# A change to a kernel

A Trainium2 kernel in Tile. Each change is traced through the code before it is run; then its result is given, and at the end why.

## The inputs

From the reference program:

~~~python
kernel_name = 'mk_conv_preact_d4_conv_nhwc128_35ac63'
~~~

The reference program's inputs, by name, type and shape:

~~~text
x: float32 [4, 56, 56, 128]
L0_conv_wq: float32 [128, 128]
L0_conv_bq: float32 [128]
L0_conv_wk: float32 [128, 128]
L0_conv_bk: float32 [128]
L0_conv_wv: float32 [128, 128]
L0_conv_bv: float32 [128]
L0_conv_wo: float32 [128, 128]
L0_conv_bo: float32 [128]
L0_conv_w1: float32 [128, 512]
L0_conv_b1: float32 [512]
L0_conv_w2: float32 [512, 128]
L0_conv_b2: float32 [128]
L0_conv_g1: float32 [128]
L0_conv_be1: float32 [128]
L0_conv_g2: float32 [128]
L0_conv_be2: float32 [128]
L1_conv_We: float32 [128, 256]
L1_conv_be: float32 [128]
L1_conv_Wn: float32 [128, 256]
L1_conv_bn: float32 [128]
L2_conv_wK: float32 [2, 1, 32, 16, 16, 2]
L2_conv_wKs: float32 [32, 1]
L2_conv_bKs: float32 [32]
L2_conv_wQ: float32 [2, 1, 32, 16, 16, 2]
L2_conv_wQs: float32 [32, 1]
L2_conv_bQs: float32 [32]
L2_conv_wV: float32 [2, 1, 32, 16, 16, 2]
L2_conv_wVs: float32 [32, 1]
L2_conv_bVs: float32 [32]
L2_conv_wP: float32 [2, 32, 1, 32, 32, 2]
L2_conv_wPs: float32 [1, 32]
L2_conv_bPs: float32 [1]
L2_conv_wM0: float32 [2, 1, 1, 32, 32, 2]
L2_conv_wM0s: float32 [1, 1]
L2_conv_bM0s: float32 [1]
L2_conv_wM1: float32 [2, 1, 1, 32, 32, 2]
L2_conv_wM1s: float32 [1, 1]
L2_conv_bM1s: float32 [1]
L2_conv_norm_g: float32 [6]
L2_conv_norm_b: float32 [6]
L3_conv_W: float32 [128, 128, 3, 1]
L3_conv_b: float32 [128]
~~~

## The kernel

This version passes the check below. Parts that the changes do not touch are left out, as marked.

~~~python
import functools
import math
from contextlib import ExitStack
import numpy as np
import concourse.bacc as bacc
import concourse.bass as bass
import concourse.tile as tile
from concourse import mybir
from concourse.bass_utils import run_bass_kernel_spmd
F32 = mybir.dt.float32
AF = mybir.ActivationFunctionType
ALU = mybir.AluOpType
AX = mybir.AxisListType
PSUM = bass.MemoryType.PSUM
DRAM = bass.MemoryType.DRAM
P = 128
B = 4
HH = 56
TOK = HH * HH
NB = 448
NBLK = TOK // NB
# ... lines 22 to 26 left out
def bc(ap, axis, n):
    ap = ap.unsqueeze(axis)
    shape = list(ap.shape)
    shape[axis] = n
    return ap.to_broadcast(shape)
# ... lines 32 to 71 left out
def load_pack(k, pool, name, pack, owners):
    ap, places = pack
    t = pool.tile(list(ap.shape), F32, name="t_" + name)
    k.nc.sync.dma_start(t, ap)
    for n, shape, c in places:
        v = t[:shape[0], c:c + math.prod(shape[1:])]
        if len(shape) > 2:
            dims = ["d%d" % i for i in range(1, len(shape))]
            v = v.rearrange("p (%s) -> p %s" % (" ".join(dims), " ".join(dims)), **dict(zip(dims, shape[1:])))
        for prefix, owner in owners:
            if n.startswith(prefix):
                setattr(owner, n[len(prefix):], v)
def make_consts(k, pool):
# ... lines 85 to 87 left out
    k.ones = pool.tile([P, P], F32, name="c_ones")
# ... lines 89 to 97 left out
def l0_host(i):
# ... lines 99 to 104 left out
    for n in "qk":
        wt = np.zeros((P, 2, P), f)
# ... lines 107 to 129 left out
def group_norm_stats(k, pool, psum, xt, tag):
# ... lines 131 to 136 left out
    ps = psum.tile([P, 512], F32, tag="mm", name="gn_ps")
    nc.tensor.matmul(ps[:, 0:1], k.g4, mv[:, 0:1], start=True, stop=True)
    mr = pool.tile([P, 2], F32, tag=tag + "mr", name="gn_mr")
# ... lines 140 to 151 left out
def layer_norm(k, pool, psum, src, dst, g, be):
    nc = k.nc
    for j0 in range(0, NBLK, 4):
# ... lines 155 to 157 left out
        for q, j in enumerate(js):
# ... lines 159 to 161 left out
            sq = pool.tile([P, NB], F32, tag="sq", name="ln_sq", bufs=2)
# ... lines 163 to 174 left out
        k.nc.scalar.activation(out, ps, AF.Identity, bias=bias)
# ... lines 176 to 182 left out
def window_attention(k, w, xw, xf):
    nc, tc = k.nc, k.tc
    scale = 1.0 / math.sqrt(32.0)
    with ExitStack() as es:
        big = es.enter_context(tc.tile_pool(name="w_big", bufs=1))
        wk = es.enter_context(tc.tile_pool(name="w_wk", bufs=2))
        ps_s = es.enter_context(tc.tile_pool(name="w_ps_s", bufs=1, space=PSUM))
        psum = es.enter_context(tc.tile_pool(name="w_ps", bufs=2, space=PSUM))
        mr = group_norm_stats(k, wk, psum, xw, "g")
# ... lines 192 to 248 left out
def fast_windows(k, w, xw, xf, mr, beside, Q, K, V, h1, inverse):
    nc, tc = k.nc, k.tc
    scale = 1.0 / math.sqrt(32.0)
    heads = [slice(32 * h, 32 * h + 32) for h in range(4)]
    halves = [slice(0, 64), slice(64, P)]
    N = 8 * WIN
# ... lines 255 to 258 left out
    with ExitStack() as es:
        big = es.enter_context(tc.tile_pool(name="w_big", bufs=1))
        wk = es.enter_context(tc.tile_pool(name="w_wk", bufs=2))
        psum = es.enter_context(tc.tile_pool(name="w_ps", bufs=2, space=PSUM))
# ... lines 263 to 279 left out
        outs, columns, squares, roots, chunk = {}, {}, {}, {}, 0
# ... lines 281 to 311 left out
        def score(g):
# ... lines 313 to 320 left out
            nc.scalar.activation(pT[:, :16 * WIN].rearrange("p (a n) -> p a n", a=2), ss[:, :, :8 * WIN], AF.Exp,
                                 scale=scale, bias=k.wkeys)
        def value(g):
            xg, kT, qd, vd, pT = fixed[g % BUFS]
            o = wk.tile([P, 2, 2, 4, 32], F32, name="w_o", bufs=3)
            for a in range(2):
# ... lines 327 to 335 left out
                nc.vector.tensor_mul(o[:, a].rearrange("p b h d -> p h b d"), po[:, :, :, 0:32], bc(rec, 3, 32))
            outs[g] = o
        def turn(g):
            o = outs.pop(g)
# ... lines 340 to 349 left out
        def output(g):
            pf = bank()
            nc.tensor.matmul(pf[:, :N], w.wo, columns.pop(g).rearrange("p a q b t -> p (a q b t)"), start=True, stop=True)
            evac(k, 1 if late else g, xf[:, g * N:(g + 1) * N], pf[:, :N], w.bvo)
        def central(g):
            pc = bank()
            nc.tensor.matmul(pc[:, :N], k.centre, xf[:, group(g)], start=True, stop=True)
            squares[g] = wk.tile([P, N], F32, name="w_sq")
            nc.scalar.activation(squares[g], pc[:, :N], AF.Square)
            copy(k, late, h1[:, group(g)], pc[:, :N])
        def variance(g):
# ... lines 361 to 364 left out
            nc.tensor.matmul(var[32 * q:32 * q + 32, :N], k.ones_c[:, 0:32], squares.pop(g), start=True, stop=True)
        def root(i):
            nc.scalar.activation(inverse[:, i, :], roots[i][:, :N], AF.Sqrt, scale=1024.0, bias=eps)
# ... lines 368 to 370 left out
        def divide(g):
            q = g % HALF
            pr = bank()
            rows = slice(32 * q, 32 * q + 32)
            nc.tensor.matmul(pr[:, :N], k.ones[rows, :], inverse[rows, g // HALF, :], start=True, stop=True)
            nc.vector.tensor_mul(h1[:, group(g)], h1[:, group(g)], pr[:, :N])
        def attended(g):
            nonlocal chunk
            b = group(g)
            for dst, wt, bias in ((Q, w.fq, w.fbq), (K, w.fk, w.fbk)):
                pm = bank()
                nc.tensor.matmul(pm[:, :N], wt, h1[:, b], start=True, stop=True)
                nc.scalar.activation(dst[:, b], pm[:, :N], AF.Identity, bias=bias)
            while chunk < 25 and (g == NG - 1 or chunk * P + 4 * P <= b.stop):
                pm = bank()
                m = min(4, 25 - chunk)
                for i in range(m):
                    c = chunk + i
                    for o in halves if c == 24 else (slice(0, P),):
                        nc.tensor.matmul(pm[o, i * P:(i + 1) * P], h1[:, c * P:min(c * P + P, TOK)], w.fv,
# ... lines 391 to 393 left out
        steps = beside(bank)
        root_next = False
        def step(root):
            nonlocal root_next
            if root or not root_next:
                root_next = next(steps, None) == "root"
# ... lines 400 to 416 left out
        while not root_next and next(steps, "end") not in ("root", "end"):
            pass
# ... lines 419 to 422 left out
        for _ in steps:
            pass
# ... lines 425 to 428 left out
    def use(banks):
        source.append(banks)
        return finish, len(rest)
    return use
def global_attention(k, w, xf):
    nc, tc = k.nc, k.tc
    scale = 1.0 / math.sqrt(32.0)
    with ExitStack() as es:
        big = es.enter_context(tc.tile_pool(name="a_big", bufs=1))
        wk = es.enter_context(tc.tile_pool(name="a_wk", bufs=3))
        psum = es.enter_context(tc.tile_pool(name="a_ps", bufs=2, space=PSUM))
        h1 = big.tile([P, TOK], F32, tag="h1", name="a_h1")
        layer_norm(k, wk, psum, xf, h1, w.g1, w.be1)
        qa = big.tile([P, 2, 2, TOK], F32, name="a_qa")
        ka = big.tile([P, 2, TOK], F32, name="a_ka")
        for i in range(2):
            nc.gpsimd.memset(qa[64 - 64 * i:128 - 64 * i, :, i, :], 0.0)
        for j in range(NBLK):
            for p in range(2):
# ... lines 448 to 452 left out
                for i in range(2):
                    o = slice(64 * i, 64 * i + 64)
# ... lines 455 to 463 left out
        oT = big.tile([P, TOK], F32, tag="h1", name="a_oT")
        mx7 = big.tile([KC, NKC, 2, NBLK], F32, name="a_mx7")
        for p in range(2):
            rows = slice(0, 97)
            for c in range(NKC):
                cs = slice(c * KC, (c + 1) * KC)
                for j in range(NBLK):
                    for i in range(2):
                        pm = psum.tile([P, 512], F32, tag="mm", name="a_p1")
                        nc.tensor.matmul(pm[:KC, :NB], qa[rows, p, i, cs], ka[rows, p, blk(j)], start=True, stop=True)
                        nc.vector.tensor_reduce(mx7[:, c, i, j:j + 1], pm[:KC, :NB], AX.X, ALU.max)
            mx = wk.tile([KC, NKC, 2], F32, name="a_mx")
            nc.vector.tensor_reduce(mx, mx7, AX.X, ALU.max)
            for j in range(NBLK):
# ... lines 478 to 484 left out
            for j in range(NBLK):
                po = psum.tile([P, 512], F32, tag="acc", name="a_po")
                for c in range(NKC):
                    cs = slice(c * KC, (c + 1) * KC)
# ... lines 489 to 492 left out
                    nc.scalar.activation(pT, ss[:, :, :NB], AF.Exp, scale=scale)
# ... lines 494 to 497 left out
                for i in range(2):
                    d = slice(64 * i + 32, 64 * i + 64)
                    nc.vector.reciprocal(rec[d], po[d, :NB])
                    o = slice(64 * p + 32 * i, 64 * p + 32 * i + 32)
                    nc.vector.tensor_mul(oT[o, blk(j)], po[64 * i:64 * i + 32, :NB], rec[d])
                    nc.scalar.activation(oT[o, blk(j)], oT[o, blk(j)], AF.Identity, bias=w.bv[o])
        for j in range(NBLK):
# ... lines 505 to 510 left out
WHOLE = slice(0, NB)
# ... lines 512 to 514 left out
def fast_layer(k, w, xw, xf, x1, st, beside, mr):
    nc, tc = k.nc, k.tc
    scale = 1.0 / math.sqrt(32.0)
    heads = [slice(32 * h, 32 * h + 32) for h in range(4)]
    half = (slice(0, 64), slice(64, 128))
    with ExitStack() as es:
        big = es.enter_context(tc.tile_pool(name="f_big", bufs=1))
        qT = big.tile([P, TOK], F32, name="f_qT")
        kT = big.tile([P, TOK], F32, name="f_kT")
        va = big.tile([P, 25, P], F32, name="f_va")
        oT = big.tile([P, TOK], F32, name="f_oT")
        inverse = big.tile([P, 2, 8 * WIN], F32, name="f_inverse")
        use = fast_windows(k, w, xw, xf, mr, beside, qT, kT, va, oT, inverse)
        ring = es.enter_context(tc.tile_pool(name="f_ring", bufs=1)).tile([P, RING, NB], F32, name="f_ring")
        wk = es.enter_context(tc.tile_pool(name="f_wk", bufs=2))
        pm = es.enter_context(tc.tile_pool(name="f_ps", bufs=1, space=PSUM)).tile([P, 8, 512], F32, name="f_pm")
# ... lines 531 to 533 left out
        blocks = [Env() for _ in range(NBLK)]
        queue, ready = [], []
        def by_ones(j):
            return LAST_ONES if j == NBLK - 1 else BY_ONES
# ... lines 538 to 564 left out
        def value(j, c, part):
            e = blocks[j]
            e.po = pm[:, 7, :]
            for h in range(4):
                o = half[h % 2] if c == 24 else slice(0, P)
# ... lines 570 to 575 left out
        def values(room):
            while ready and room > 0:
                j, c, part = ready.pop(0)
                if room == 1 and part == WHOLE:
                    part = slice(0, NB // 2)
                    ready.insert(0, (j, c, slice(NB // 2, NB)))
# ... lines 582 to 584 left out
        def remainder(j):
            ss = bank(0)
            for h in range(4):
                nc.tensor.matmul(ss[half[h % 2], h // 2, :NB], kT[heads[h], 24 * P:TOK], qT[heads[h], blk(j)],
                                 start=True, stop=True)
            blocks[j].p24 = wk.tile([P, 2, NB], F32, name="f_p24")
            nc.scalar.activation(blocks[j].p24, ss[:, 0:2, :NB], AF.Exp, scale=scale)
        def finish(j, left=None):
            e = blocks[j]
            pd = bank(j < NBLK - 1)
            for n, p in enumerate([e.acc] + [slots(j, c) for c in by_ones(j)]):
                for h in range(4):
                    nc.tensor.matmul(pd[heads[h], 0, :NB], k.ones[:, 0:32], p[:, h, :], start=(n == 0), stop=False)
# ... lines 598 to 600 left out
            for h in range(4):
                o = half[h % 2]
                nc.tensor.matmul(pd[heads[h], 0, :NB], k.ones[o, 0:32], e.p24[o, h // 2, :], start=False, stop=True)
# ... lines 604 to 612 left out
            if j == NBLK - 1:
# ... lines 614 to 617 left out
        def centre(i, n):
            pc = pm[:, n, :NB]
            nc.tensor.matmul(pc, k.centre, xf[:, blk(i)], start=True, stop=True)
            nc.scalar.activation(qT[:, blk(i)], pc, AF.Square)
            nc.scalar.copy(oT[:, blk(i)], pc)
        def deviation(i0, m, n):
# ... lines 624 to 627 left out
            nc.scalar.activation(r, pm[:32 * m, n, :NB], AF.Sqrt, scale=1024.0, bias=eps[:32 * m])
            nc.vector.reciprocal(r, r)
        def divide(i0, m, n):
            for q in range(m):
                rows = slice(32 * q, 32 * q + 32)
                nc.tensor.matmul(pm[:, n + q, :NB], k.ones[rows, :], kT[rows, blk(i0)], start=True, stop=True)
# ... lines 634 to 636 left out
        N = 8 * WIN
        parts = [slice(wi * N, (wi + 1) * N) for wi in range(8)]
        made = {}
        def hidden(wi):
            hT = made[wi] = ring[:, 4 * (wi % 2):4 * (wi % 2) + 4, :N]
            for f in range(4):
                nc.tensor.matmul(pm[:, f, :N], w.f1[:, f * P:(f + 1) * P], oT[:, parts[wi]], start=True, stop=True)
                nc.scalar.activation(hT[:, f, :], pm[:, f, :N], AF.Gelu, bias=w.fb1[:, f:f + 1])
# ... lines 645 to 652 left out
        def result(wi):
            ts, hT = parts[wi], made.pop(wi)
# ... lines 655 to 673 left out
        with tc.manual_schedule(engines={mybir.EngineType.PE, mybir.EngineType.Activation, mybir.EngineType.DVE}):
            t, special, n_bank = 0, 0, 0
            def scores(n):
# ... lines 677 to 685 left out
                nc.scalar.activation(ring[:, slot:slot + m, :], ss[:, :m, :NB], AF.Exp, scale=scale)
                for q in range(t // 4, (t + m) // 4):
                    queue.append((*divmod(q, 24), WHOLE))
# ... lines 689 to 702 left out
            while t < 96 * NBLK:
# ... lines 704 to 709 left out
                if special < NBLK and t >= 96 * special + 7 and (not special or hasattr(blocks[special - 1], "raw")):
# ... lines 711 to 715 left out
                    if not j:
                        ready.append((0, 24, WHOLE))
                    else:
                        started = hasattr(blocks[j], "po")
                        finish(j - 1, j if started else None)
                        if not started:
                            ready.append((j, 24, WHOLE))
            last = NBLK - 1
# ... lines 724 to 726 left out
                values(4)
            copied = finish(last)
            divide(0, 4, 4)
            copied()
            centre(4, 2)
            hidden(0)
            hidden(1)
            result(0)
            nc.tensor.matmul(pm[:, 5, :NB], w.wo, oT[:, blk(last)], start=True, stop=True)
            output(last, pm[:, 5, :NB])
            centre(5, 6)
            hidden(2)
            centre(6, 7)
            result(1)
            deviation(4, 3, 5)
            hidden(3)
            result(2)
            divide(4, 3, 5)
            for wi in range(3, 8):
                if wi < 7:
                    hidden(wi + 1)
                result(wi)
# ... lines 749 to 756 stand in the diff
        for f in range(4):
# ... lines 758 to 765 stand in the diff
            setattr(w, n, f)
        w.fb1 = pool.tile([P, 4], F32, name="w_fb1")
        nc.vector.tensor_add(w.fb1, ps[:, 4:8], w.b1)
# ... lines 769 to 774 stand in the diff
    for j in range(NBLK):
        nc.vector.bn_stats(st[:, j, :], x[:, blk(j)])
        yield
    mv = wk.tile([P, 2], F32, name="i_mv")
    nc.vector.bn_aggr(mv, st.rearrange("p a b -> p (a b)"))
    ps = psum.tile([P, 512], F32, tag="mm", name="i_ps")
    nc.tensor.matmul(ps[:, 0:1], k.g4, mv[:, 0:1], start=True, stop=True)
    yield
    mr = k.mr[:, b, :]
    t = wk.tile([P, 2], F32, name="i_t")
    nc.vector.tensor_copy(mr[:, 0:1], ps[:, 0:1])
    nc.vector.tensor_sub(t[:, 0:1], mv[:, 0:1], mr[:, 0:1])
    nc.vector.scalar_tensor_tensor(t[:, 0:1], t[:, 0:1], t[:, 0:1], mv[:, 1:2], ALU.mult, ALU.add)
    nc.tensor.matmul(ps[:, 1:2], k.g4, t[:, 0:1], start=True, stop=True)
    nc.scalar.activation(t[:, 1:2], ps[:, 1:2], AF.Sqrt, bias=k.eps)
    yield
# ... lines 791 to 807 stand in the diff
            q = n % 4
            if q == 0:
# ... lines 810 to 848 stand in the diff
            nc.tensor.matmul(ps[:, layer, i, 1, :], bias, k.ident, start=not layer, stop=True)
    yield
# ... lines 851 to 857 stand in the diff
        norm = wk.tile([1, 2, 2, 4], F32, name="z_norm%d" % layer, bufs=1)
        both, limit = bounds[layer]
        nc.vector.tensor_reduce(norm, both.rearrange("p i a (h d) -> p i a h d", h=4), AX.X, ALU.add)
        bounds[layer] = norm, limit
    yield
def scores_are_small(k, bounds, pool, wk):
    nc = k.nc
    most = wk.tile([1, 2, 4], F32, name="z_most", bufs=1)
    for layer, (norm, limit) in enumerate(bounds):
        if not layer:
            nc.vector.tensor_scalar_mul(norm[:, :, 0, :], norm[:, :, 0, :], k.longest)
        nc.scalar.activation(norm, norm, AF.Sqrt)
        nc.vector.tensor_add(norm[:, :, 0, :], norm[:, :, 0, :], norm[:, :, 1, :])
        nc.vector.scalar_tensor_tensor(most[:, layer, :], norm[:, 0, 0, :], 1.0 / limit, norm[:, 1, 0, :],
                                       ALU.mult, ALU.mult)
    top = wk.tile([1, 1], F32, name="z_top1", bufs=1)
    nc.vector.tensor_reduce(top, most.rearrange("p a h -> p (a h)"), AX.X, ALU.max)
    k.small = pool.tile([1, 1], mybir.dt.int32, name="z_small")
    nc.vector.tensor_scalar(k.small, top, math.sqrt(32.0), None, ALU.is_lt)
    return nc.values_load(k.small[0:1, 0:1], min_val=0, max_val=1)
def mlp(k, w, xf, xw, x1, st):
    nc, tc = k.nc, k.tc
    N = 8 * WIN
    with ExitStack() as es:
        big = es.enter_context(tc.tile_pool(name="m_big", bufs=1))
        wk = es.enter_context(tc.tile_pool(name="m_wk", bufs=2))
        psum = es.enter_context(tc.tile_pool(name="m_ps", bufs=2, space=PSUM))
        y = big.tile([P, TOK], F32, name="m_y")
        parts = [slice(wi * N, (wi + 1) * N) for wi in range(8)]
        def hidden(ts):
            hT = wk.tile([P, 4, N], F32, name="m_hT")
            for f in range(4):
                ph = psum.tile([P, 512], F32, tag="mm", name="m_ph", bufs=4)
                nc.tensor.matmul(ph[:, :N], w.f1[:, f * P:(f + 1) * P], y[:, ts], start=True, stop=True)
                nc.scalar.activation(hT[:, f, :], ph[:, :N], AF.Gelu, bias=w.fb1[:, f:f + 1])
# ... lines 893 to 895 left out
        squares, roots = {}, {}
        root = wk.tile([P, 1], F32, name="m_root")
        nc.scalar.activation(root, k.eps, AF.Sqrt)
        def central(wi):
# ... lines 900 to 902 left out
            squares[wi] = wk.tile([P, N], F32, name="m_sq", bufs=3)
            if wi < 4:
                nc.scalar.activation(squares[wi], pc[:, :N], AF.Square)
                nc.vector.tensor_copy(yb, pc[:, :N])
            else:
                nc.scalar.copy(yb, pc[:, :N])
                nc.gpsimd.tensor_mul(squares[wi], yb, yb)
        def deviation(wi):
            pv = psum.tile([P, 512], F32, tag="v", name="m_pv")
            nc.tensor.matmul(pv[:, :N], k.ones_c, squares.pop(wi), start=True, stop=True)
            roots[wi] = wk.tile([P, N], F32, name="m_r", bufs=8)
            nc.scalar.activation(roots[wi], pv[:, :N], AF.Sqrt, bias=k.eps)
        def divide(wi):
            if wi < 8:
                r = roots.pop(wi)
# ... lines 918 to 938 left out
        ahead = hidden(parts[0])
        for wi, ts in enumerate(parts):
            hT = ahead
            if wi < 7:
                ahead = hidden(parts[wi + 1])
# ... lines 944 to 965 left out
def edge_layer(k, w, x1, st):
# ... lines 967 to 969 left out
    quarters = [slice(32 * q, 32 * q + 32) for q in range(4)]
    with ExitStack() as es:
        big = es.enter_context(tc.tile_pool(name="e_big", bufs=1))
        wk = es.enter_context(tc.tile_pool(name="e_wk", bufs=2))
        psum = es.enter_context(tc.tile_pool(name="e_ps", bufs=1, space=PSUM))
        def bank():
            return psum.tile([P, 512], F32, tag="mm", name="e_mm")
        xg = big.tile([P, TOK], F32, name="e_xg")
        shift = wk.tile([P, 1], F32, name="e_shift", bufs=1)
        ready = {}
        def normed(j):
            if j < 2:
                apply_norm(k, xg[:, blk(j)], xf[:, blk(j)], mr)
            elif j < NBLK:
                nc.scalar.activation(xg[:, blk(j)], xf[:, blk(j)], AF.Identity, bias=shift, scale=mr[:, 1:2])
        def project(j):
            if j >= NBLK:
# ... lines 987 to 989 left out
            def first(r):
                nc.tensor.matmul(pa[r][:, :NB], w.W1[:, r, :], xg[:, blk(j)], start=True, stop=True)
            first(0)
# ... lines 993 to 997 left out
            for r in range(1, 4):
                first(r)
# ... lines 1000 to 1002 left out
        def evacuate(j, part):
            if j >= NBLK:
                return
            pc, pa, c, a = ready[j]
            for r in range(2 * part, 2 * part + 2):
                nc.scalar.activation(a[:, r, :], pa[r][:, :NB], AF.Identity, bias=w.be[:, r:r + 1])
                if r == 0:
                    nc.scalar.copy(c.rearrange("p r l m -> p (r l m)"), pc[:, :NB])
            if part == 1:
                nc.scalar.activation(xf[:, blk(j)], xf[:, blk(j)], AF.Identity, bias=w.bn)
        def terms(j, m, t, r0, r1, e):
            pc, _, c, a = ready[j]
            if e == "d":
                c = pc[:, :NB].rearrange("p (r l m) -> p r l m", r=4, l=8)
            cm = bc(c[:, r0:r1, :, m], 3, HH)
# ... lines 1018 to 1038 left out
        with tc.manual_schedule(engines={mybir.EngineType.PE, mybir.EngineType.Activation, mybir.EngineType.DVE}):
            idle = psum.tile([P, 512], F32, tag="e_pc", name="e_idle", bufs=2)
            def fill(n):
                for _ in range(n):
                    nc.tensor.matmul(idle[:, :3 * P], k.ident, bc(k.ones, 1, 3), start=True, stop=True)
            mr = group_norm_factors(k, wk, bank, st, fill)
            nc.vector.tensor_scalar(shift, mr[:, 0:1], mr[:, 1:2], -1.0, ALU.mult, ALU.mult)
# ... lines 1046 to 1052 left out
            for j in range(NBLK):
                end = j == NBLK - 1
# ... lines 1055 to 1059 left out
                for e in turns:
                    ms.append(at[e])
# ... lines 1062 to 1069 left out
                for g, e in enumerate(turns):
# ... lines 1071 to 1096 left out
                    if g == 11:
                        for r in range(4):
                            nc.tensor.matmul(acc[quarters[r], :NB].rearrange("p (l n) -> p l n", l=8), w.S[:, 1, :],
                                             bc(rest[:, r, :], 2, HH), start=False, stop=False)
                        if end:
                            po = begun(j)
                    if g == 8:
                        if ns:
                            nc.vector.tensor_reduce(rest[:, 0:2], ready[j][2][:, 0:2, :, 0:nd + 1], AX.X, ALU.add)
                        nc.vector.tensor_reduce(rest[:, 2 if ns else 0:4], ready[j][2][:, 2 if ns else 0:4, :, 0:nd], AX.X, ALU.add)
# ... lines 1107 to 1112 left out
            finish(NBLK - 1, output(*last, po))
def edge_weights(k, w, pool):
    for n, t in (("nW2", w.W2), ("nbn", w.bn)):
        r = pool.tile(list(t.shape), F32, name="e_" + n)
        k.nc.vector.tensor_scalar_mul(r, t, -1.0)
        setattr(w, n, r)
# ... lines 1119 to 1134 left out
def l2_constants():
# ... lines 1136 to 1140 left out
    def fh(freqs, scale):
# ... lines 1142 to 1145 left out
        return np.stack([np.stack(x, 1), np.stack(ix, 1)], 1) * scale
# ... lines 1147 to 1255 left out
def normed_images(k, w, st, b, wk, bank, xp, xad, xat):
    nc = k.nc
    def tiny(name):
        return wk.tile([P, HH], F32, name="s_" + name, bufs=1)
# ... lines 1260 to 1268 left out
    ps = bank()
    nc.tensor.matmul(ps[:, 0:1], k.g4, mv[:, 0:1], start=True, stop=True)
    yield
    mr = wk.tile([P, 2], F32, name="s_mr", bufs=1)
    t1 = wk.tile([P, 1], F32, name="s_t1", bufs=1)
    nc.vector.tensor_copy(mr[:, 0:1], ps[:, 0:1])
    nc.vector.tensor_sub(t1, mv[:, 0:1], mr[:, 0:1])
    nc.vector.scalar_tensor_tensor(t1, t1, t1, mv[:, 1:2], ALU.mult, ALU.add)
    yield
    ps = bank()
# ... lines 1279 to 1283 left out
    mean, sq, d = tiny("mean"), tiny("sq"), tiny("d")
# ... lines 1285 to 1292 left out
    nc.scalar.activation(t1, var, AF.Sqrt, bias=k.eps)
# ... lines 1294 to 1300 left out
    ps = bank()
# ... lines 1302 to 1309 left out
    ps = bank()
# ... lines 1311 to 1321 left out
    nc.scalar.activation(d, d, AF.Sqrt, bias=k.eps)
# ... lines 1323 to 1329 left out
    wk, psum = pools
# ... lines 1331 to 1333 left out
        ps = psum.tile([P, 512], F32, tag="row", name="s_pr")
# ... lines 1335 to 1344 left out
    wk, psum = pools
    o = slice(64 * (b % 2), 64 * (b % 2) + 64)
    for c0, c1, v in C_BLOCKS_S:
        ps = psum.tile([P, 512], F32, tag="acc", bufs=4, name="s_ps")
# ... lines 1349 to 1358 left out
        ps = psum.tile([P, 512], F32, tag="acc", bufs=4, name="s_pr2")
# ... lines 1360 to 1369 left out
        ps = psum.tile([P, 512], F32, tag="acc", bufs=4, name="s_px")
# ... lines 1371 to 1375 left out
def spectra(k, w, st, xat, images):
# ... lines 1377 to 1380 left out
    with ExitStack() as es:
        wk = es.enter_context(tc.tile_pool(name="s_wk", bufs=2))
        psum = es.enter_context(tc.tile_pool(name="s_ps", bufs=3, space=PSUM))
        tiny = es.enter_context(tc.tile_pool(name="s_pt", bufs=1, space=PSUM))
# ... lines 1385 to 1388 left out
        first = [first_transform(k, st, b, (wk, psum), st.x1 if b == B - 1 else images(b), zs) for b in range(B)]
        idle = tiny.tile([P, 512], F32, name="s_pt")
        def fill(n):
            for _ in range(n):
                nc.tensor.matmul(idle[:, :3 * P], k.ident, bc(k.ones, 1, 3), start=True, stop=True)
# ... lines 1394 to 1466 left out
def attention_weights(k, I, w, st):
    nc, tc = k.nc, k.tc
    g, g4 = st.g, st.g4
    with ExitStack() as es:
        big = es.enter_context(tc.tile_pool(name="q_big", bufs=1))
        wk = es.enter_context(tc.tile_pool(name="q_wk", bufs=2))
        psum = es.enter_context(tc.tile_pool(name="q_ps", bufs=2, space=PSUM))
# ... lines 1474 to 1494 left out
        def make(bp, c, n, b2):
# ... lines 1496 to 1499 left out
            if b2 is not None:
                if not odd:
                    odd.append(psum.tile([P, 2, B, HH], F32, tag="p", name="q_odd", bufs=1))
# ... lines 1503 to 1510 left out
        def product(bp, c, n, b2):
            u = made.pop((bp, c, n, b2))
            first, last = (c, n) == (0, 0), (c, n) == (15, 1)
# ... lines 1514 to 1536 left out
        def softmax(bp, bank, less, scale, ends=((0, 1),)):
# ... lines 1538 to 1561 left out
        between = [skips(0), skips(1)]
        ahead = 4
        for item in seq[:ahead]:
            make(*item)
        for n, item in enumerate(seq):
# ... lines 1567 to 1569 left out
            if item[1:3] == (15, 1):
                for i in range(2):
                    collect(item[0], i)
                if item[0] == 0:
                    make(1, 1, 0, None)
                    make(1, 1, 1, None)
                    between.append(softmax(0, lambda: psum.tile([P, 4, P], F32, tag="t", name="q_pt", bufs=1),
# ... lines 1577 to 1579 left out
        for steps in between:
# ... lines 1581 to 1583 left out
def attend(k, I, w, st, dd, xat, xm, softmax, beside, psum):
    nc, tc = k.nc, k.tc
    with ExitStack() as es:
        mk = es.enter_context(tc.tile_pool(name="x_wk", bufs=1))
        wk = es.enter_context(tc.tile_pool(name="u_wk", bufs=2))
# ... lines 1589 to 1626 left out
        first = (((0, 1, "p"), (1, 2, "d"), (5, 2, "p"), (3, 2, "d"), (7, 1, "d")),
                 ((0, 2, "d"), (2, 2, "d"), (6, 2, "p"), (4, 2, "d")))
        steps = {(0, 11): (softmax,), (0, 9): (softmax,), (0, 8): (softmax,), (0, 6): (softmax,), (0, 4): (softmax,),
# ... lines 1630 to 1674 left out
def mix_images(k, I, w, st, wk, bank, xat, xm):
# ... lines 1676 to 1679 left out
    def load(u):
        if u < len(parts):
            bp, w0 = parts[u]
# ... lines 1683 to 1728 left out
    for u, (bp, w0) in enumerate(parts):
# ... lines 1730 to 1747 left out
        nc.scalar.activation(out, x, AF.Identity, scale=f)
    def plus(out, x, y):
        nc.scalar.activation(out, x, AF.Identity, bias=y)
# ... lines 1751 to 1786 left out
    def add(self, engine, cost, run, after=(), takes=(), gives=(), lag=0.0, table=None):
        op = Env()
        op.engine, op.cost, op.run, op.after, op.lag, op.table = engine, cost, run, list(after), lag, table
# ... lines 1790 to 1809 left out
def half_sample(k, w, st, plan, b, half, whole, pools, rows, x2d, xm):
    nc = k.nc
    wk, bank, banks = pools.wk, pools.bank, pools.banks
# ... lines 1813 to 1821 left out
        return wk.tile(shape, F32, tag=tag, name="o_" + tag, bufs=plan.buffers.get(tag, 6))
    def slots(x, i):
        return x.rearrange("p (g s) h -> p s g h", s=4)[:, 2 * i:2 * i + 2]
    def op(engine, cost, after=(), takes=(), gives=(), **kw):
# ... lines 1826 to 1856 left out
    def over_w(src, after, gives=()):
# ... lines 1858 to 1870 left out
    def weighted(m, after, z, y, dc=None):
# ... lines 1872 to 1913 left out
    def root(name, src, after, bias):
        @op("ACT", 0.3, after, table="sqrt")
        def run():
            nc.scalar.activation(V[name], V[src], AF.Sqrt, bias=bias)
# ... lines 1918 to 1936 left out
    def scaled(pv, f, gain, after, d, y):
        @op("DVE", 1.2, after, (), [d, y])
        def run():
            for gs, p in by_group(V[pv]):
                nc.vector.scalar_tensor_tensor(V.v[:, gs], p, gain, bc(V[f][:, gs], 2, 112), ALU.mult, ALU.mult)
        return run
    def squares(src, after, sq):
        ops = []
        for i in range(2):
            def run(i=i):
                if i == 0:
                    V.sq = tile_of([P, T, HH], "sq")
                nc.scalar.activation(slots(V.sq, i), slots(V[src], i), AF.Square)
            ops.append(plan.add("ACT", 0.86, run, [after[i]] + ops, [sq] if i == 0 else []))
# ... lines 1951 to 1970 left out
    for i in range(2):
        def add(i=i):
            nc.vector.tensor_add(slots(V.att[:, :, :HH], i), slots(V.a, i), V.c[i])
        adds.append(plan.add("DVE", 0.97, add, [c, clear, load_a], (), [ds[i]]))
    sq = buf("sq")
    V.att_ = None
    def squares_of_att(i):
        if i == 0:
            V.sq = tile_of([P, T, HH], "sq")
        nc.scalar.activation(slots(V.sq, i), slots(V.att[:, :, :HH], i), AF.Square)
    sqs = []
    for i in range(2):
        sqs.append(plan.add("ACT", 0.86, lambda i=i: squares_of_att(i), [adds[i]] + sqs, [sq] if i == 0 else []))
    w1, z1, z = over_w("att", adds)
    var = sums("s1", k.ones_px, "sq", HH, sqs, [sq])
# ... lines 1986 to 1988 left out
    def roots():
        V.r = tile_of([P, 2, G], "r")
        nc.scalar.activation(V.r[:, 0], V.s1, AF.Sqrt, bias=k.eps)
        nc.scalar.activation(V.r[:, 1], V.s1, AF.Sqrt, bias=w.eps2, scale=w.c1)
# ... lines 1993 to 1998 left out
    var = sums("f", k.ones[:112], "t1", 32, [square], [t1])
# ... lines 2000 to 2004 left out
    def skip():
        nc.gpsimd.tensor_mul(V.a, V.att[:, :, :HH], bc(V.fs, 2, HH))
# ... lines 2007 to 2012 left out
    for i in range(2):
        def add2(i=i):
            nc.vector.tensor_add(slots(V.a, i), slots(V.a, i), V.c[i])
        adds2.append(plan.add("DVE", 0.97, add2, [c, skip], (), [ds[i]]))
    clear = padded("g", tg, [inv])
    gelus = []
    for i in range(2):
        def gelu(i=i):
            nc.scalar.activation(slots(V.g[:, :, :HH], i), slots(V.a, i), AF.Gelu, bias=w.bg)
        gelus.append(plan.add("ACT", 0.95, gelu, [adds2[i], clear] + gelus, table="gelu"))
# ... lines 2023 to 2037 left out
    def constant():
        nc.scalar.activation(xh(), xh(), AF.Identity, bias=w.bo)
    @op("POOL", 2.8, [skip, w1] + sqs)
    def normed():
        nc.gpsimd.tensor_mul(V.att[:, :, :HH], V.att[:, :, :HH], bc(V.f1, 2, HH))
# ... lines 2043 to 2048 left out
    var = sums("q", k.ones[:112], "t1", 32, [square], [t1])
# ... lines 2050 to 2064 left out
    def less_mean():
        nc.gpsimd.tensor_add(V.v[:, :, :HH], V.v[:, :, :HH], bc(V.dcs, 2, HH))
# ... lines 2067 to 2069 left out
    for i in range(2):
# ... lines 2071 to 2074 left out
        adds3.append(plan.add("DVE", 1.24, add3, [c, w2], (), [ds[i]] + ([tg] if i else [])))
    sq = buf("sq")
    sqs = squares("a", adds3, sq)
    var = sums("r5", k.ones_px, "sq", HH, sqs, [sq])
# ... lines 2079 to 2084 left out
    for i in range(2):
        def last(i=i):
            ts = slice(14 * i, 14 * i + 14)
            nc.gpsimd.tensor_mul(V.a[:, ts], V.a[:, ts], bc(V.f5[:, ts], 2, HH))
# ... lines 2089 to 2095 left out
        whole.done.append(plan.add("DVE", 1.1, stats, [p]))
    @op("DVE", 1.77, whole.done[-2:])
    def sums_a():
        nc.vector.tensor_reduce(whole.nl[:, t0:t0 + T], xh(), AX.X, ALU.add)
    @op("DVE", 3.0, whole.done[-2:])
    def sums_l():
        nc.vector.tensor_reduce(whole.na[:, half], xh().rearrange("p l a -> p a l"), AX.X, ALU.add)
    whole.sums = (whole.sums if half else []) + [sums_a, sums_l]
def last_layer(k, w, plan, b, whole, pools, out):
    nc = k.nc
    wk, bank, banks = pools.wk, pools.bank, pools.banks
# ... lines 2107 to 2112 left out
        return wk.tile(shape, F32, tag=tag, name="o_" + tag, bufs=plan.buffers.get(tag, 2))
    def op(engine, cost, after=(), takes=(), gives=(), **kw):
# ... lines 2115 to 2124 left out
        V.ps = bank()
# ... lines 2126 to 2138 left out
    def root():
        nc.scalar.activation(V.r, V.pv[:, 0:1], AF.Sqrt, bias=k.eps)
    @op("DVE", 1.0, [root])
    def scale():
# ... lines 2143 to 2153 left out
    @op("DVE", 1.2, [scale, over_l], (), [b3])
# ... lines 2155 to 2169 left out
        V.ps = ps = bank()
# ... lines 2171 to 2180 left out
    for i, (j, n) in enumerate(pieces):
        d, o = buf("d"), buf("o")
        def spread(i=i, j=j, n=n):
            V["o%d" % i] = x = tile_of([P, 16, HH], "o")[:, :n]
            nc.gpsimd.tensor_add(x, bc(V.s12[:, 0, j:j + n], 2, HH), bc(V.s12[:, 1, :], 1, n))
        def convolve(i=i, j=j, n=n):
            V["d%d" % i] = pd = banks()
# ... lines 2188 to 2201 left out
        p2 = plan.add("PE", 0.3 * n, convolve, [scale] + whole.done, [d])
        whole.convolve.append(p2)
# ... lines 2204 to 2206 left out
def attended_rows(k, st, plan, bp, pools):
# ... lines 2208 to 2210 left out
    rows.y, rows.ops, first = {}, [], []
    rows.of = {}
    units = [(2 * bp + b2, half) for b2 in range(2) for half in range(2)]
    for c0 in range(0, 32, 8):
# ... lines 2215 to 2217 left out
        def turn(c0=c0, L=L):
# ... lines 2219 to 2221 left out
            L.pt = pools.banks().rearrange("p i (c t) -> p (i c) t", c=4)
            for c in range(8):
                nc.tensor.transpose(L.pt[:112, c, :], st.y[:, bp, c0 + c].rearrange("p i r -> p (i r)"), k.ident)
        p = plan.add("PE", 1.8, turn, first, [d] + ([("y0", u) for u in units] if c0 == 0 else []))
        first = first or [p]
        for b, half in units:
# ... lines 2228 to 2231 left out
            rows.ops.append(plan.add("DVE" if dve else "ACT", 0.4, copy_rows, [p], (), [d]))
            rows.of.setdefault((b, half), []).append(rows.ops[-1])
# ... lines 2234 to 2265 left out
def outputs(k, w, st, ys, x2d, xm, out, psum):
    tc = k.tc
    with ExitStack() as es:
        pools = Env()
        pools.wk = es.enter_context(tc.tile_pool(name="o_wk", bufs=2))
# ... lines 2271 to 2273 left out
        def banks():
# ... lines 2275 to 2277 left out
        pools.bank, pools.banks = bank, banks
        def x_pool():
            if not opened:
                ys.close()
                opened.append(es.enter_context(tc.tile_pool(name="o_x", bufs=3, side="right")))
# ... lines 2283 to 2286 left out
        plan = Plan(a=4, t=5, y0=4, y=3, z=2, t0=2, t1=2, v=3, sq=1, x=3, o=3, b=2, d=3)
# ... lines 2288 to 2290 left out
        wholes = [Env() for _ in range(B)]
# ... lines 2292 to 2295 left out
        for b, op in ((1, wholes[3].spread[0]), (2, wholes[3].factors)):
            for p in wholes[b].convolve:
                p.after.append(op)
        plan.issue([int(n) for n in OUTPUT_ORDER.split()])
def group_norm_factors(k, pool, bank, st, fill):
# ... lines 2301 to 2303 left out
    ps = bank()
    fill(2)
    nc.tensor.matmul(ps[:, 0:1], k.g4, mv[:, 0:1], start=True, stop=True)
    fill(1)
    mr = pool.tile([P, 2], F32, tag="mr", name="gf_mr")
    nc.vector.tensor_copy(mr[:, 0:1], ps[:, 0:1])
    t = pool.tile([P, 1], F32, tag="gt", name="gf_t")
    nc.vector.tensor_sub(t, mv[:, 0:1], mr[:, 0:1])
    nc.vector.tensor_mul(t, t, t)
    nc.vector.tensor_add(t, t, mv[:, 1:2])
    ps = bank()
    nc.tensor.matmul(ps[:, 0:1], k.g4, t, start=True, stop=True)
    fill(1)
    nc.scalar.activation(t, ps[:, 0:1], AF.Sqrt, bias=k.eps)
    nc.vector.reciprocal(mr[:, 1:2], t)
    return mr
def l3_host(i):
    return {"w3_W": i["L3_conv_W"][:, :, :, 0].transpose(1, 2, 0), "w3_b": i["L3_conv_b"].reshape(P, 1)}
def build(k, packs, I, out):
    nc, tc = k.nc, k.tc
    with ExitStack() as es:
        cp = es.enter_context(tc.tile_pool(name="const", bufs=1))
        dp = es.enter_context(tc.tile_pool(name="dram", bufs=1, space=DRAM))
        x2d = dp.tile([B, P, HH, HH], F32, name="x2d")
        xad = dp.tile([B - 1, P, HH, HH], F32, name="xad")
        xat = dp.tile([B, HH, P, HH], F32, name="xat")
        xm = dp.tile([B, HH, P, HH], F32, name="xm")
        x1s = ExitStack()
        x1p = x1s.enter_context(tc.tile_pool(name="x1p", bufs=1, side="right"))
        x1w = x1p.tile([P, HH + 1, HH], F32, name="x1")
        x1 = x1w[:, :HH, :]
        dd = dp.tile([3, 4, 2, 16, NB], F32, name="dd")
        l2p = es.enter_context(tc.tile_pool(name="l2", bufs=1))
        st = Env()
        st.x1 = x1w
        st.norm = l2p.tile([P, B, 2, HH], F32, name="norm")
        with tc.tile_pool(name="w01", bufs=1) as wp, tc.tile_pool(name="io", bufs=1) as io:
            xw = io.tile([P, TOK], F32, name="xw")
            with ExitStack() as pre:
                xs = pre.enter_context(tc.tile_pool(name="i_x", bufs=B - 1))
                x = [xw] + [xs.tile([P, TOK], F32, name="i_x") for _ in range(B - 1)]
# ... lines 2345 to 2355 stand in the diff
                wk = pre.enter_context(tc.tile_pool(name="i_wk", bufs=2))
                psum = pre.enter_context(tc.tile_pool(name="i_ps", bufs=2, space=PSUM))
# ... lines 2358 to 2369 stand in the diff
                    nc.sync.dma_start(xw, x)
                xf = io.tile([P, TOK], F32, name="xf")
                st = io.tile([P, 9, 6], F32, name="x1_st")
                front(k, w0, xw, xf, x1, st)
                edge_layer(k, w1, x1, st)
                if to is not None:
                    nc.sync.dma_start(to, x1)
            def norms(b, bank):
                if b < 0:
                    return iter(())
                return normed_images(k, w2, st, b, io, bank, x1w, xad, xat)
            with tc.If(small_scores > 0) as small:
                for b in range(B):
                    first_layers(lambda *a: fast_layer(*a, functools.partial(norms, b - 1), k.mr[:, b, :]), I["x"][b],
                                 x2d[b] if b < B - 1 else None, loaded=b == 0)
            with small.Else():
                with tc.For_i(0, B, 1) as b:
                    first_layers(general_layer,
                                 I["x"][bass.ds(b, 1)].rearrange("b p t -> (b p) t"),
                                 x2d[bass.ds(b, 1)].rearrange("b p l n -> (b p) l n"))
                with tc.tile_pool(name="n_x", bufs=2) as xs, tc.tile_pool(name="n_ps", bufs=2, space=PSUM) as psum:
                    for b in range(B - 1):
                        xp = xs.tile([P, HH, HH], F32, name="n_x")
                        nc.sync.dma_start(xp, x2d[b])
                        for _ in normed_images(k, w2, st, b, io, lambda: psum.tile([P, 512], F32, name="n_ps"), xp,
                                               xad, xat):
                            pass
        x2s = ExitStack()
        x2p = x2s.enter_context(tc.tile_pool(name="x2", bufs=2, side="right"))
        def images(b):
            if b not in loaded:
                xp = loaded[b] = x2p.tile([P, HH + 1, HH], F32, name="s_x2")
                for o in (slice(0, 29), slice(29, HH)):
# ... lines 2403 to 2408 left out
        nc.sync.dma_start(x2d[B - 1], x1)
# ... lines 2410 to 2413 left out
        st.dc = l3p.tile([1, B, HH], F32, name="dc")
        with tc.tile_pool(name="xh", bufs=1) as xp:
            st.xh = xp.tile([112, B, 2, 32, HH], F32, name="xh")
            with tc.tile_pool(name="sp", bufs=1) as sp:
# ... lines 2418 to 2420 left out
                st.apart = dp.tile([8, 16, B, 64], F32, name="apart")
                with tc.tile_pool(name="g_wk", bufs=1, side="right") as wk:
# ... lines 2423 to 2432 left out
                st.AT = st.atp.tile([112, 16, B, 64], F32, name="AT")
                last_softmax = attention_weights(k, I, w2, st)
            psum = es.enter_context(tc.tile_pool(name="l2_ps", bufs=2, space=PSUM))
            attend(k, I, w2, st, dd, xat, xm, last_softmax, conv_weights(k, w2, l2p), psum)
            ats.close()
        w2.slot = es.enter_context(tc.tile_pool(name="slot", bufs=1)).tile([P, 4, P], F32, name="slot")
        nc.vector.tensor_copy(w2.slot, bc(k.ident[:, 0::32], 2, P))
        outputs(k, w2, st, ys, x2d, xm, out, psum)
def kernel(**inputs):
# ... lines 2442 to 2450 left out
    out = nc.dram_tensor("out", (B, P, HH, HH), F32, kind="ExternalOutput").ap()
# ... lines 2452 to 2458 left out
~~~

## The check

Each version is built for the chip and then run in the instruction-level simulator with its race detector on. The run must end, and the outputs must be finite and agree with the reference within bounds. A version can fail by a data race, a semaphore race, a deadlock, NaN or inf, wrong values, a read of memory that it has not written, or a refusal by the build. The simulator fills memory that was never written with NaN and refuses most reads of bytes that still belong to an earlier tile. Tile gives a tile its slot at its first write; tiles of one tag take their slots in the order in which the code first writes them, while other ready work may be reordered; a deadlock over slots is found when the kernel is built.

## Change 1, to the kernel above

~~~diff
--- before.py
+++ after.py
@@ -749,8 +749,9 @@
             statistics(7)
 def attention_bias(k, w, pool):
     nc = k.nc
-    with k.tc.tile_pool(name="b_ps", bufs=1, space=PSUM) as psum:
-        ps = psum.tile([P, 512], F32, name="b_p")
+    psum = k.tc.tile_pool(name="b_ps", bufs=1, space=PSUM)
+    ps = psum.__enter__().tile([P, 512], F32, name="b_p")
+    if True:
         nc.tensor.matmul(ps[:, 0:1], w.wo, w.bv, start=True, stop=True)
         for i, t in enumerate((w.wq, w.wk, w.wv)):
             nc.tensor.matmul(ps[:, 1 + i:2 + i], t, w.be1, start=True, stop=True)
@@ -758,8 +759,9 @@
             nc.tensor.matmul(ps[:, 4 + f:5 + f], w.w1[:, f * P:(f + 1) * P], w.be2, start=True, stop=True)
         for n, t, g in (("fq", w.wq, w.g1), ("fk", w.wk, w.g1), ("fv", w.wv, w.g1), ("f1", w.w1, w.g2)):
             f = pool.tile(list(t.shape), F32, name="w_" + n)
-            nc.vector.tensor_scalar_mul(f, t, g)
+            nc.gpsimd.tensor_scalar_mul(f, t, g)
             setattr(w, n, f)
+    def added():
         for i, (n, bias) in enumerate((("bvo", w.bo), ("fbq", w.bq), ("fbk", w.bk), ("fbv", w.bv))):
             f = pool.tile([P, 1], F32, name="w_" + n)
             nc.vector.tensor_add(f, ps[:, i:i + 1], bias)
@@ -769,6 +771,8 @@
         nc.tensor.matmul(ps[:, 8:9], w.wo, w.fbv, start=True, stop=True)
         w.fbvo = pool.tile([P, 1], F32, name="w_fbvo")
         nc.vector.tensor_add(w.fbvo, ps[:, 8:9], w.bo)
+        psum.__exit__(None, None, None)
+    return added
 def norm_steps(k, x, b, wk, psum):
     nc = k.nc
     st = wk.tile([P, NBLK, 6], F32, name="i_st")
@@ -791,17 +795,18 @@
     nc.vector.reciprocal(mr[:, 1:2], t[:, 1:2])
     nc.vector.scalar_tensor_tensor(t[:, 0:1], mr[:, 0:1], -1.0, mr[:, 1:2], ALU.mult, ALU.mult)
     sq = wk.tile([P, TOK], F32, name="i_sq")
-    nc.scalar.activation(sq, x, AF.Square, bias=t[:, 0:1], scale=mr[:, 1:2])
+    for o in (slice(0, 4 * NB), slice(4 * NB, TOK)):
+        nc.scalar.activation(sq[:, o], x[:, o], AF.Square, bias=t[:, 0:1], scale=mr[:, 1:2])
     k.squares[b] = sq
     yield
-def input_norms(k, x, pool, wk, psum, between):
+def input_norms(k, x, pool, wk, psum, weights):
     nc = k.nc
     k.mr = pool.tile([P, B, 2], F32, name="mr0")
     k.longest = pool.tile([1, 1], F32, name="longest")
     k.squares = {}
     tops = wk.tile([P, NBLK], F32, name="i_tops", bufs=1)
     banks = {}
-    def measure(b):
+    def products(b):
         sq = k.squares.pop(b)
         for j in range(NBLK):
             n = NBLK * b + j
@@ -810,39 +815,66 @@
                 banks[n // 4] = psum.tile([P, 512], F32, tag="i_len", name="i_len", bufs=3)
             nc.tensor.matmul(banks[n // 4][32 * q:32 * q + 32, :NB], k.ones[:, 0:32], sq[:, blk(j)],
                              start=True, stop=True)
-            if q == 3:
-                nc.vector.tensor_reduce(tops[:, n // 4:n // 4 + 1], banks.pop(n // 4)[:, :NB], AX.X, ALU.max)
+    def longest(b):
+        for n in range((NBLK * b + 3) // 4, (NBLK * b + NBLK) // 4):
+            nc.vector.tensor_reduce(tops[:, n:n + 1], banks.pop(n)[:, :NB], AX.X, ALU.max)
+    ps = psum.tile([1, 2, 2, 2, P], F32, tag="z_p", name="z_p", bufs=1)
+    def fill(n):
+        for _ in range(n):
+            nc.tensor.matmul(ps[:, 0].rearrange("p i a c -> p (i a c)")[:, :3 * P], k.ones[:, 0:1], bc(k.ones, 1, 3),
+                             start=True, stop=True)
     steps = [norm_steps(k, x[b], b, wk, psum) for b in range(B)]
+    work = weights(ps)
     for _ in range(NBLK + 1):
         next(steps[0])
-    for b in range(B):
-        ahead = steps[b + 1] if b + 1 < B else iter(())
+    for b in range(1, B):
         for n in range(NBLK + 1):
-            next(ahead, None)
+            next(steps[b])
             if n in (1, 4):
-                next(steps[b])
-        next(between, None)
-        if b:
-            measure(b - 1)
-    for _ in between:
-        pass
-    measure(B - 1)
+                next(steps[b - 1])
+            if n == 5 and b > 1:
+                fill(3)
+                products(b - 2)
+            if n == 5 and b == 3:
+                next(work)
+        if b == 2:
+            longest(0)
+    longest(1)
+    fill(2)
+    next(steps[3])
+    next(steps[3])
+    products(2)
+    longest(2)
+    next(work)
+    next(work)
+    products(3)
+    next(work)
+    next(work)
+    longest(3)
     top = wk.tile([P, 1], F32, name="i_top", bufs=1)
     nc.vector.tensor_reduce(top, tops, AX.X, ALU.max)
+    fill(2)
     pt = psum.tile([P, 512], F32, tag="i_len", name="i_pt", bufs=3)
     nc.tensor.matmul(pt[0:1, :P], top, k.ident, start=True, stop=True)
+    fill(4)
+    next(work)
     nc.vector.tensor_reduce(k.longest, pt[0:1, :P], AX.X, ALU.max)
-def score_bounds(k, w, bounds, wk, psum, limits=(76.0, 64.0)):
+def score_bounds(k, w, bounds, wk, ps, limits=(76.0, 64.0)):
     nc = k.nc
-    ps = psum.tile([1, 2, 2, 2, P], F32, tag="z_p", name="z_p", bufs=1)
+    squares = []
+    for layer in range(2):
+        for wt in (w.wq, w.wk):
+            sq = wk.tile([P, P], F32, name="z_sq", bufs=4)
+            if layer:
+                nc.gpsimd.tensor_scalar_mul(sq, wt, w.g1)
+                nc.gpsimd.tensor_mul(sq, sq, sq)
+            else:
+                nc.gpsimd.tensor_mul(sq, wt, wt)
+            squares.append(sq)
+    yield
     for layer in range(2):
         for i, (wt, bias) in enumerate(((w.wq, w.bq), (w.wk, w.bk))):
-            sq = wk.tile([P, P], F32, name="z_sq", bufs=4)
-            if layer:
-                nc.vector.tensor_scalar_mul(sq, wt, w.g1)
-                nc.vector.tensor_mul(sq, sq, sq)
-            else:
-                nc.vector.tensor_mul(sq, wt, wt)
+            sq = squares.pop(0)
             nc.tensor.matmul(ps[:, layer, i, 0, :], k.ones[:, 0:1], sq, start=True, stop=True)
             if layer:
                 nc.tensor.matmul(ps[:, layer, i, 1, :], w.be1, wt, start=True, stop=False)
@@ -851,7 +883,8 @@
     for layer in range(2):
         both = wk.tile([1, 2, 2, P], F32, name="z_both")
         nc.vector.tensor_scalar_mul(both[:, :, 0, :], ps[:, layer, :, 0, :], float(P) if layer else 1.0)
-        nc.scalar.activation(both[:, :, 1, :], ps[:, layer, :, 1, :], AF.Square)
+        nc.vector.tensor_copy(both[:, :, 1, :], ps[:, layer, :, 1, :])
+        nc.gpsimd.tensor_mul(both[:, :, 1, :], both[:, :, 1, :], both[:, :, 1, :])
         bounds.append((both, limits[layer]))
     yield
     for layer in range(2):
@@ -2345,11 +2378,10 @@
                 w0, w1, w2 = Env(), Env(), Env()
                 owners = (("const_", k), ("in_w0_", w0), ("in_w1_", w1), ("in_w2_", w2))
                 for b in range(B):
-                    if b == 3:
-                        load_pack(k, wp, "first", packs["first"], owners)
                     nc.sync.dma_start(x[b], I["x"][b])
                     if b == 0:
                         load_pack(k, cp, "shared", packs["shared"], owners)
+                load_pack(k, wp, "first", packs["first"], owners)
                 load_pack(k, wp, "edge", packs["edge"], owners)
                 load_pack(k, l2p, "images", packs["images"], owners)
                 make_consts(k, cp)
@@ -2358,12 +2390,14 @@
                 pre.enter_context(tc.manual_schedule(engines={mybir.EngineType.PE, mybir.EngineType.Activation,
                                                               mybir.EngineType.DVE}))
                 bounds = []
-                def between():
+                def weights(ps):
+                    yield from score_bounds(k, w0, bounds, wk, ps)
+                    added = attention_bias(k, w0, wp)
+                    edge_weights(k, w1, wp)
                     yield
-                    yield from score_bounds(k, w0, bounds, wk, psum)
-                    attention_bias(k, w0, wp)
-                    edge_weights(k, w1, wp)
-                input_norms(k, x, wp, wk, psum, between())
+                    added()
+                    yield
+                input_norms(k, x, wp, wk, psum, weights)
                 small_scores = scores_are_small(k, bounds, wp, wk)
             def first_layers(front, x, to, loaded=False):
                 if not loaded:
~~~

### Trace

1. The hunks in diff order.
 - `attention_bias`: pool `b_ps` (one PSUM bank) is entered by hand, the `w_` weight products move to `nc.gpsimd`, and the additions move into a closure `added`, which exits the pool.
 - `norm_steps`: the square of `x` into `i_sq` is split at column 4 * 448 = 1792.
 - `input_norms`, first part: `measure` splits into `products` (matmuls into `i_len`) and `longest` (reductions into `tops`). `z_p` is allocated here and `fill` writes it.
 - `input_norms`, second part: the calls are re-sequenced, with `work` advanced by hand.
 - `score_bounds`: squares of the weights move to `nc.gpsimd` with tag `z_sq`, bufs 4; one more yield is added. `both[:, :, 1, :]` is copied by DVE and squared on `gpsimd`.
 - `build`: the `first` pack is loaded after all of `x`; the generator `weights` replaces `between`.

2. PSUM space. `i_ps` has bufs 2: tag `mm` 2 banks, `i_len` 3 banks, and `z_p` at 2*2*2*128*4 = 4096 bytes = 2 banks, which makes 7. `b_ps` adds 1, for 8 banks of 8. The Trainium skill's PSUM page gives 8 banks per partition, so it just fits. `b_ps` opens after `i_ps` and closes in `added()`, and no other pool is opened between, so the nesting order holds.

3. Does the generator run far enough? `score_bounds` yields after the squares, after the products, after `both` and after `norm`: 4. `weights` yields after `edge_weights` (5) and after `added()` (6). The calls of `next(work)` are one at `b == 3`, two after `longest(2)`'s line, two after `products(3)`, and one after `fill(4)`: 6. The pool is therefore exited and `bounds` holds both `norm` tiles before `scores_are_small`. No `StopIteration` arises.

4. GpSimd operands. `nc.gpsimd.tensor_scalar_mul(f, t, g)` and the `z_sq` products take SBUF weights and `[P, 1]` SBUF scalars. `both` is SBUF; its PSUM source is read by `nc.vector.tensor_copy`, so GpSimd touches no PSUM. Every one of the four `z_sq` tiles has its own slot, popped in the order layer 0 wq, wk, layer 1 wq, wk, the order of the matmul loop. That matches.

5. `fill` writes `ps[:, 0]`, 384 of the 512 floats in the first bank of `z_p`, on one partition, `start=True`. Could it break an accumulation? The only open pair is layer 1 (`start=True, stop=False`, then `start=not layer`), in the second bank and within one generator step, with no `fill` between. Could it spoil layer 0's products? `fill(2)` stands before the second `next(work)`, and the later ones come after the third, where `both` has been read; Tile orders the overwrite after that read. Closed.

6. `i_sq` with bufs 2. `steps[b]` has 7 yields of `bn_stats`, then yields 8, 9 and 10; the tenth follows the square. sq0 is written at b=1, n=4; sq1 at b=2, n=4; `products(0)` follows at n=5. sq2 at b=3, n=4 takes sq0's slot, whose last reader is already earlier on PE. `products(1)` at n=5 frees sq1 for sq3. No cycle. The split halves 0..1791 and 1792..3135 cover all of `sq`.

7. `i_len` with bufs 3, and who fills `tops`? NBLK = 3136 / 448 = 7, so over B = 4 there are 28 products in 7 banks, numbers 0 to 6, four to a bank. `products(0)` writes n = 0..6: bank 0 full, bank 1 with quarters 0 to 2. `products(1)` writes n = 7..13: bank 1's last quarter, bank 2 full, bank 3 with two quarters. `products(2)` writes n = 14..20: bank 3 finished, bank 4 full, one quarter of bank 5. `products(3)` writes n = 21..27: bank 5 finished, bank 6.

8. The reductions are `for n in range((NBLK * b + 3) // 4, (NBLK * b + NBLK) // 4)`, one column of `tops` each. For b=0: range(3 // 4, 7 // 4) = range(0, 1), column 0. For b=1: range(10 // 4, 14 // 4) = range(2, 3), column 2. For b=2: range(17 // 4, 21 // 4) = range(4, 5), column 4. For b=3: range(24 // 4, 28 // 4) = range(6, 7), column 6. Does any call cover bank 1, whose last quarter comes in `products(1)`? A start of 1 would be needed at b=1, but the rounding up gives 2. Banks 3 and 5 are missed in the same way, since starts of 3 and 5 became 4 and 6.

9. Compare the removed line: `if q == 3:` reduced at n = 3, 7, 11, 15, 19, 23, 27, so it wrote columns 0 to 6, all seven. The new code writes 0, 2, 4, 6 only. Is there another writer of `tops`? It is made by `wk.tile([P, NBLK], F32, name="i_tops", bufs=1)`, with no memset, and the whole of `input_norms` is printed between the kernel and the diff. Columns 1, 3 and 5 are never written.

10. The reader: `nc.vector.tensor_reduce(top, tops, AX.X, ALU.max)` covers all seven columns. It therefore reads 12 bytes per partition that nothing wrote. Those bytes hold the simulator's NaN, or whatever an earlier tile left there. The result goes on through the matmul with `k.ident` into `k.longest` and the comparison that selects the layer path.

11. Do the unread banks also block slots? Banks 1, 3 and 5 keep matmuls as their only accessors, and Tile generates a release that depends on all accessors of a tile; banks 4 to 6 and `i_pt` can take slots after those matmuls. The dictionary entries left unpopped add no access. No deadlock is shown by the printed lines.

12. Loading `first` after `x` only moves the DMA; the reads of `w0` in `score_bounds` follow it in the code and Tile orders them. `k.g4`, `k.eps` and `k.ones` come from `shared` or `make_consts`, which are ahead of `input_norms`.

13. Weighing: banks, generators and engine rules close. The missing columns of `tops` are certain on every schedule, because Python's ranges fix them. The first fault to be met should be the reduction into `top` reading never-written columns; NaN further on would be its consequence, so the unwritten read ranks ahead of a NaN finding.

Verdict before the run: it reads memory that it has not written, or goes out of bounds (chance of passing: 3 in 100).

### Result

The version read memory that it had not written, or went out of bounds.

~~~text
RuntimeError: Attempt to read data for sbuf tensor i_tops_120 (id: 24) accessed memory that's partially uninitialized
~~~

## Trying a fix

Steps 8 to 10 found this fault: `i_tops_120` in the message is `tops`, "partially uninitialized" in columns 1, 3 and 5. The start of the range in `longest` must round down, so that each bank completed by `products(b)` is reduced once; a memset would drop their maxima.

~~~diff
--- before.py
+++ after.py
@@ -817,5 +817,5 @@
                              start=True, stop=True)
     def longest(b):
-        for n in range((NBLK * b + 3) // 4, (NBLK * b + NBLK) // 4):
+        for n in range(NBLK * b // 4, (NBLK * b + NBLK) // 4):
             nc.vector.tensor_reduce(tops[:, n:n + 1], banks.pop(n)[:, :NB], AX.X, ALU.max)
     ps = psum.tile([1, 2, 2, 2, P], F32, tag="z_p", name="z_p", bufs=1)
~~~

The ranges become 0, then 1 and 2, then 3 and 4, then 5 and 6, so all seven columns are written, each bank after its fourth quarter. The added reads could hold slots: `products(1)` needs banks 1, 2 and 3 after `longest(0)` frees bank 0, and `products(2)` needs 3, 4 and 5 after `longest(1)` frees 1 and 2. Three buffers suffice. What remains is a second fault in left-out code or in the by-hand pool, which seems unlikely. Chance of passing: 91 in 100.

The patched version passed the check.

The run confirms that reducing each completed bank once satisfies the check, with three `i_len` buffers and the pool closed by hand; it was a simulator run, not one on a chip. The patch cures the fault: the maxima of banks 1, 3 and 5 now enter `tops`. It gives up no part of the change, and the printed code shows no other place to mend. No hunk of the change was tested alone.

## Why change 1 failed

The rule that decides the case is that every element a `tensor_reduce` reads must have been written; it comes from the check, whose simulator fills unwritten memory with NaN. Before the change, `if q == 3:` stood inside the product loop, so a bank that spans two images was still reduced at its fourth quarter.

By the code a chip would be harmed too: three of seven banks would be left out of the maximum that enters the choice of layer path, and the three columns would bring in whatever bytes lay there; not run.

The trace in hindsight. Step 8 decided it by working out the four ranges, and steps 9 and 10 added the absent writer and the full-width reader. Recounted, the starts 0, 2, 4, 6 and ends 1, 3, 5, 7 stand, as do 28 products in 7 banks, 8 PSUM banks, six yields against six `next(work)` calls, and 12 unwritten bytes per partition. Step 12 rested partly on left-out lines for where `k.g4` and `k.eps` come from. The patched version differs from the failing one by one line, so its pass clears, in the simulator, the doubts about pool nesting, `fill` and the `i_sq` slots; step 11's unread banks no longer occur there.

To carry over. When a reduction done inside a loop is moved to a separate loop over groups that straddle its batches, list the indices each batch covers and check that together they write every column the later reduction reads.
